# A change to a kernel

A Trainium2 kernel in Tile. Each change is traced through the code before it is run; then its result is given, and at the end why.

## The inputs

From the reference program:

~~~python
kernel_name = 'mk_sandwich_d2_jaxref_r8_be8f3e'
~~~

The reference program's inputs, by name, type and shape:

~~~text
L0_attn_x: float32 [4, 1024, 128]
L0_attn_Wqkv: float32 [384, 128]
L0_attn_Wout: float32 [128, 128]
L0_ffn_w_ln1: float32 [128]
L0_ffn_Wq: float32 [128, 1024]
L0_ffn_Wkva: float32 [128, 48]
L0_ffn_Wkvb: float32 [16, 512]
L0_ffn_Wo: float32 [1024, 128]
L0_ffn_w_ln2: float32 [128]
L0_ffn_Wgate: float32 [128, 8]
L0_ffn_expert_bias: float32 [8]
L0_ffn_Wg: float32 [8, 128, 64]
L0_ffn_Wu: float32 [8, 128, 64]
L0_ffn_Wd: float32 [8, 64, 128]
L0_ffn_sWg: float32 [1, 128, 64]
L0_ffn_sWu: float32 [1, 128, 64]
L0_ffn_sWd: float32 [1, 64, 128]
L1_attn_w_qkv: float32 [128, 384]
L1_ffn_U1: float32 [128, 32]
L1_ffn_V1: float32 [32, 512]
L1_ffn_b1: float32 [512]
L1_ffn_U2: float32 [512, 32]
L1_ffn_V2: float32 [32, 128]
L1_ffn_b2: float32 [128]
~~~

## The kernel

This version passes the check below. Parts that the changes do not touch are left out, as marked.

~~~python
import math
from collections import deque
from contextlib import ExitStack
import concourse.bass as bass
import concourse.tile as tile
from concourse import mybir
from concourse._compat import with_exitstack
from concourse.masks import make_identity
F32 = mybir.dt.float32
AF = mybir.ActivationFunctionType
ALU = mybir.AluOpType
AX = mybir.AxisListType
PSUM = bass.MemoryType.PSUM
P = 128
B, T, D = 4, 1024, 128
NT = T // P
H = 16
NG = 4
DK = 8
EPS = 1e-5
E, I = 8, 64
R = 16
NEG = -1e30
LEAST = -3e38
class Task:
    def __init__(self, gen):
        self.gen = gen
        self.done = False
    def piece(self):
        if not self.done and next(self.gen, self.gen) is self.gen:
            self.done = True
        return not self.done
    def finish(self):
        while self.piece():
            pass
@with_exitstack
def sandwich(ctx: ExitStack, tc: tile.TileContext, a: dict, out: bass.AP):
    nc = tc.nc
    ET = mybir.EngineType
    ctx.enter_context(tc.manual_schedule(engines={ET.PE, ET.Activation, ET.DVE, ET.Pool}))
    const = ctx.enter_context(tc.tile_pool(name="const", bufs=1))
    pool1 = ctx.enter_context(tc.tile_pool(name="pool1", bufs=1))
    pool2 = ctx.enter_context(tc.tile_pool(name="pool2", bufs=2))
    pool3 = ctx.enter_context(tc.tile_pool(name="pool3", bufs=3))
    pool4 = ctx.enter_context(tc.tile_pool(name="pool4", bufs=4))
    ps_s = ctx.enter_context(tc.tile_pool(name="ps_s", bufs=3, space=PSUM))
    ps_av = ctx.enter_context(tc.tile_pool(name="ps_av", bufs=1, space=PSUM))
    ps_m = ctx.enter_context(tc.tile_pool(name="ps_m", bufs=1, space=PSUM))
    def ctile(shape, name):
        return const.tile(shape, F32, tag=name, name=name)
    def load(shape, src, name):
        t = ctile(shape, name)
        nc.sync.dma_start(out=t, in_=src)
        return t
    def mtile(name):
        return ps_m.tile([P, 512], F32, tag="m", name=name)
    xs = []
    for b in range(B):
        xb = ctile([P, NT, D], f"x{b}")
# ... lines 60 to 62 left out
    wqkv_n = pool2.tile([P, 4, D], F32, tag="ta", name="wqkv_n")
# ... lines 64 to 68 left out
    stage = pool1.tile([P, 5 * 512], F32, tag="h", name="stage")
# ... lines 70 to 94 left out
    b1 = load([P, 4], a["L1_ffn_b1"].rearrange("(f p) -> p f", p=P), "b1")
    u2 = load([P, 4, 32], a["L1_ffn_U2"].rearrange("(f p) r -> p f r", p=P), "u2")
# ... lines 97 to 138 left out
    def prepare_weights():
# ... lines 140 to 164 left out
        blocks = pool1.tile([P, NG, 4, R], F32, tag="attT", name="blocks")
# ... lines 166 to 173 left out
        wqn_T = pool1.tile([P, NG, P], F32, tag="att", name="wqn_T")
        wqn = pool2.tile([P, NG, P], F32, tag="ta", name="wqn")
# ... lines 176 to 208 left out
        for s, w in ((0, w3q), (1, w3k)):
            nc.gpsimd.memset(w, 0.0)
            nc.gpsimd.tensor_copy(
                w[:, :, :, 0:DK], w3_n[:, s * D : (s + 1) * D].rearrange("p (g j d) -> p g j d", g=NG, j=4)
            )
        nc.gpsimd.tensor_copy(w3v, w3_n[:, 2 * D : 3 * D])
        nc.vector.tensor_scalar(swd, swd, 0.5, None, ALU.mult)
        yield
    def stats(src):
        mv = pool2.tile([P, NT, 2], F32, tag="mv", name="mv")
        for i in range(NT):
            st = pool3.tile([P, 6], F32, tag="st", name="st")
            nc.vector.bn_stats(st, src[:, i, :])
            nc.vector.bn_aggr(mv[:, i, :], st)
        return mv
    def inv_root(v):
        rs = pool3.tile([P, NT], F32, tag="rs", name="rs")
        nc.vector.tensor_scalar(rs, v, EPS, None, ALU.add)
        nc.gpsimd.tensor_tensor(rs, rs, minus_half, ALU.pow)
        return rs
    def spread(t):
        return t.unsqueeze(2).to_broadcast([P, NT, D])
    def normed(src, dst):
        mv = stats(src)
        rs = inv_root(mv[:, :, 1])
        nc.gpsimd.tensor_tensor(dst, src, spread(mv[:, :, 0]), ALU.subtract)
        nc.gpsimd.tensor_tensor(dst, dst, spread(rs), ALU.mult)
        return mv, rs
    def add_normed(b, y):
        t = pool2.tile([P, NT, D], F32, tag="xn", name="ynorm")
        normed(y, t)
        nc.gpsimd.tensor_tensor(xs[b], xs[b], t, ALU.add)
    def transposed(dst, src, c, weight=None, at=None):
        ps = mtile("ps_t")
        for i in range(4):
            nc.tensor.transpose(ps[:, i * P : (i + 1) * P], src[:, 4 * c + i, :], ident)
        at = 512 * c if at is None else at
        cols = slice(at, at + 512)
        if weight is None:
            nc.scalar.copy(dst[:, cols], ps)
        else:
            nc.scalar.activation(dst[:, cols], ps, AF.Copy, scale=weight)
    def new_xT(name, tag="xT"):
        return pool2.tile([P, T], F32, tag=tag, name=name)
    def normed_transposed(b, xT):
        xn = pool2.tile([P, NT, D], F32, tag="xn", name="xn")
        normed(xs[b], xn)
        yield
        for c in range(2):
            transposed(xT, xn, c)
            yield
    def project8(dst, w, g, xT, c, evacuate):
        cols = slice(512 * c, 512 * c + 512)
        ps = mtile("ps_p")
        nc.tensor.matmul(ps, lhsT=w[:, g].rearrange("p j r -> p (j r)"), rhs=xT[:, cols], start=True, stop=True)
        evacuate(dst[:, cols], ps)
    def values8(xT, w, g, evacuate):
        v = pool3.tile([P, NT, 4, 32], F32, tag="v", name="v")
        nc.gpsimd.memset(v[:, :, :, DK : DK + 1], 1.0)
        nc.gpsimd.memset(v[:, :, :, DK + 1 : 32], 0.0)
        ps = mtile("ps_v")
        for kt in range(NT):
            nc.tensor.matmul(
                ps[:, kt * 32 : (kt + 1) * 32], lhsT=xT[:, kt * P : (kt + 1) * P], rhs=w[:, 32 * g : 32 * g + 32],
                start=True, stop=True,
            )
        evacuate(v[:, :, :, 0:DK], ps[:, 0 : NT * 32].rearrange("p (t j d) -> p t j d", t=NT, j=4))
        return v
    def out_projection(attT, w, c, evacuate):
        ps = mtile("ps_o")
        n = w.shape[1]
        for i in range(4):
            tok = slice(i * P, (i + 1) * P)
            for g in range(n):
                nc.tensor.matmul(
                    ps[:, i * P : (i + 1) * P], lhsT=attT[:, g, tok], rhs=w[:, g, :], start=g == 0, stop=g == n - 1
                )
        evacuate(c, ps.rearrange("p (i e) -> p i e", i=4))
    def to_tokens(num, dst, width):
        ps = mtile("ps_a")
        for i in range(4):
            nc.tensor.transpose(ps[:, i * P : (i + 1) * P], num[:, i * P : (i + 1) * P], ident)
        ps4 = ps.rearrange("p (i j r) -> p i j r", i=4, j=4)
        rec = pool2.tile([P, 4, 4], F32, tag="rec3", name="rec3")
        nc.vector.reciprocal(rec, ps4[:, :, :, width])
        nc.vector.tensor_tensor(
            dst.rearrange("p i (j d) -> p i j d", j=4), ps4[:, :, :, 0:width],
            rec.unsqueeze(3).to_broadcast([P, 4, 4, width]), ALU.mult,
        )
    class First:
        width, has_max, scale = DK, False, 1.0
        def __init__(self, b):
            self.b = b
        def prepare(self, g):
            if g == 0:
                self.att = pool2.tile([P, NT, D], F32, tag="y", name="att1")
                self.xT = new_xT("xT1")
                self.unit = {}
                yield from normed_transposed(self.b, self.xT)
            if g % 2 == 0:
                self.qT = pool3.tile([P, 2, T], F32, tag="qT", name="qT")
                self.kT = pool2.tile([P, 2, T], F32, tag="kT", name="kT")
            qT, kT = self.qT[:, g % 2], self.kT[:, g % 2]
            scale = 1.0 / float(math.sqrt(DK))
            for c in range(2):
                project8(qT, w1q, g, self.xT, c, lambda o, i: nc.vector.tensor_scalar(o, i, scale, None, ALU.mult))
                yield
                project8(kT, w1k, g, self.xT, c, lambda o, i: nc.vector.tensor_copy(o, i))
                yield
            v = values8(self.xT, w1v, g, lambda o, i: nc.vector.tensor_copy(o, i))
            self.unit[g] = qT, kT, v
            yield
        def key_rows(self, g, pp, jj):
            qT, kT, v = self.unit[g]
            r = slice(32 * (2 * pp + jj), 32 * (2 * pp + jj) + 32)
            return qT[r], kT[r]
        def values(self, g, kt, j):
            return self.unit[g][2][:, kt, j, :]
        def clip(self, o):
            nc.vector.tensor_scalar(o, o, float(math.exp(10.0)), float(math.exp(-10.0)), ALU.min, ALU.max)
        def result(self, g, h):
            return self.att[:, 4 * h : 4 * h + 4, 32 * g : 32 * g + 32]
        def tail(self):
            b = self.b
            y = pool1.tile([P, NT, D], F32, tag="y1", name="y1")
            for c in range(2):
                attT = pool1.tile([P, 1, 512], F32, tag="attT", name="att1T")
                transposed(attT[:, 0], self.att, c, at=0)
                yield
                out_projection(attT, w1o, c, lambda c, ps: nc.vector.tensor_copy(y[:, 4 * c : 4 * c + 4, :], ps))
                yield
            add_normed(b, y)
            yield
    def roped(dst, w, w_sw, xT):
        for c in range(2):
            cols = slice(512 * c, 512 * c + 512)
            pa = mtile("pa")
            nc.tensor.matmul(pa, lhsT=w, rhs=xT[:, cols], start=True, stop=True)
            ta = pool2.tile([P, 512], F32, tag="ta", name="ta")
            nc.vector.tensor_tensor(ta, pa, cos[:, cols], ALU.mult)
            yield
            pb = mtile("pb")
            nc.tensor.matmul(pb, lhsT=w_sw, rhs=xT[:, cols], start=True, stop=True)
            tb = pool2.tile([P, 512], F32, tag="tb", name="tb")
            nc.vector.tensor_tensor(tb, pb, sin[:, cols], ALU.mult)
            nc.gpsimd.tensor_tensor(dst[:, cols], ta, tb, ALU.add)
            yield
    class Second:
        width, has_max, scale = R, True, 0.125
        def __init__(self, b):
            self.b = b
        def prepare(self, g):
            b = self.b
            if g == 0:
                self.unit = {}
                self.x0 = pool2.tile([P, NT, D], F32, tag="y", name="x0")
                mv, rs = normed(xs[b], self.x0)
                ms = pool2.tile([P, NT], F32, tag="ms", name="ms")
                nc.vector.tensor_tensor(ms, rs, rs, ALU.mult)
                nc.vector.tensor_tensor(ms, ms, mv[:, :, 1], ALU.mult)
                r2 = inv_root(ms)
                xr = pool2.tile([P, NT, D], F32, tag="xn", name="xr")
                nc.gpsimd.tensor_tensor(xr, self.x0, spread(r2), ALU.mult)
                yield
                self.xT = new_xT("xT2")
                for c in range(2):
                    transposed(self.xT, xr, c, wln1)
                    yield
                self.kT = pool2.tile([P, 2, T], F32, tag="kT", name="kT2")
                flat = lambda w: w.rearrange("p j r -> p (j r)")
                yield from roped(self.kT[:, 0], flat(wkr), flat(wkr_sw), self.xT)
                for pp in (1, 0):
                    nc.gpsimd.tensor_tensor(
                        self.kT[:, pp], self.kT[:, 0], m_row[:, pp : pp + 1].to_broadcast([P, T]), ALU.add
                    )
                yield
                self.v = pool2.tile([P, NT, 32], F32, tag="v2", name="v2l")
                nc.gpsimd.memset(self.v[:, :, R : R + 1], 1.0)
                nc.gpsimd.memset(self.v[:, :, R + 1 : 32], 0.0)
                ps = mtile("ps_v2")
                for kt in range(NT):
                    nc.tensor.matmul(
                        ps[:, kt * R : (kt + 1) * R], lhsT=self.xT[:, kt * P : (kt + 1) * P], rhs=wkva[:, 0:R],
                        start=True, stop=True,
                    )
                nc.scalar.copy(self.v[:, :, 0:R], ps[:, 0 : NT * R].rearrange("p (t c) -> p t c", t=NT))
                yield
            qT = pool3.tile([P, 2, T], F32, tag="qT", name="qT2")
            for pp in range(2):
                pair = 2 * g + pp
                yield from roped(
                    qT[:, pp], w2q[:, 2 * pair : 2 * pair + 2].rearrange("p h r -> p (h r)"),
                    wq_sw[:, 2 * pair : 2 * pair + 2].rearrange("p h r -> p (h r)"), self.xT,
                )
            self.unit[g] = qT
        def query_rows(self, g, pp, jj):
            r = slice(64 * jj, 64 * jj + 64)
            return self.unit[g][r, pp], self.kT[r, pp]
        key_rows = query_rows
        def values(self, g, kt, j):
            return self.v[:, kt, :]
        def clip(self, o):
            pass
        def negate(self, g, h, mx):
            neg = pool2.tile([P, 4, P], F32, tag="neg", name="neg")
            nc.gpsimd.memset(neg, 0.0)
            for pp in range(2):
                nc.vector.tensor_reduce(neg[:, :, R + pp : P : 64], mx[:, :, pp], AX.X, ALU.max, negate=True)
            yield
            ps = mtile("ps_n")
            for i in range(4):
                nc.tensor.transpose(ps[:, i * P : (i + 1) * P], neg[:, i, :], ident)
            qT = self.unit[g]
            cols = slice(512 * h, 512 * h + 512)
            for pp in range(2):
                nc.vector.tensor_tensor(qT[:, pp, cols], ps, qT[:, pp, cols], ALU.add)
            yield
        def result(self, g, h):
            if g == 0 and h == 0:
                self.att = pool1.tile([P, NT, H * R], F32, tag="att", name="att")
            return self.att[:, 4 * h : 4 * h + 4, 64 * g : 64 * g + 64]
        def tail(self):
            b = self.b
            x2 = self.x0
            def residual(c, ps):
                t = slice(4 * c, 4 * c + 4)
                nc.vector.tensor_tensor(x2[:, t, :], ps, x2[:, t, :], ALU.add)
            for c in range(2):
                attT = pool1.tile([P, 2, 512], F32, tag="attT", name="attT2")
                for s in range(2):
                    transposed(attT[:, s], self.att[:, :, s * P : (s + 1) * P], c, at=0)
                    yield
                out_projection(attT, w2o, c, residual)
                yield
            mv = stats(x2)
            ms = pool2.tile([P, NT], F32, tag="ms", name="ms")
            nc.vector.tensor_tensor(ms, mv[:, :, 0], mv[:, :, 0], ALU.mult)
            nc.vector.tensor_tensor(ms, ms, mv[:, :, 1], ALU.add)
            rs = inv_root(ms)
            xr = pool2.tile([P, NT, D], F32, tag="xn", name="xr2")
            nc.gpsimd.tensor_tensor(xr, x2, spread(rs), ALU.mult)
            yield
            xT = pool1.tile([P, T], F32, tag="xT4", name="xTe")
            for c in range(2):
                transposed(xT, xr, c, wln2)
                yield
            combT = []
            yield from gates(xT, combT)
            for c in range(2):
                cols = slice(512 * c, 512 * c + 512)
                h = pool1.tile([P, 5, 512], F32, tag="h", name="h")
                for pr in range(5):
                    n = P if pr < 4 else I
                    both = lambda w: w[:, 2 * pr : 2 * pr + 2].rearrange("p e i -> p (e i)")
                    pg = mtile("pg")
                    nc.tensor.matmul(
                        pg[0:n], lhsT=both(wg) if pr < 4 else swg, rhs=xT[:, cols], start=True, stop=True
                    )
                    th = pool2.tile([P, 512], F32, tag="ta", name="th")
                    nc.scalar.activation(th[0:n], pg[0:n], AF.Tanh, scale=0.5)
                    sg = pool2.tile([P, 512], F32, tag="tb", name="sg")
# ... lines 470 to 477 left out
                    else:
                        gu = pool2.tile([P, 512], F32, tag="ta", name="gu")
                        nc.vector.tensor_tensor(gu, sg, pu, ALU.mult)
                        yield
                        pc = mtile("pc")
                        nc.tensor.matmul(pc, lhsT=both(e_sel), rhs=combT[c][0:E], start=True, stop=True)
                        nc.vector.tensor_tensor(h[:, pr, :], gu, pc, ALU.mult)
                    yield
                py = mtile("py")
                for i in range(4):
                    tok = slice(i * P, (i + 1) * P)
                    for pr in range(4):
                        nc.tensor.matmul(py[:, tok], lhsT=h[:, pr, tok], rhs=wd[:, pr, :], start=pr == 0, stop=False)
                    nc.tensor.matmul(py[:, tok], lhsT=h[0:I, 4, tok], rhs=swd, start=False, stop=True)
                t = slice(4 * c, 4 * c + 4)
                nc.vector.tensor_tensor(
                    x2[:, t, :], py.rearrange("p (i e) -> p i e", i=4), x2[:, t, :], ALU.add
                )
                yield
            add_normed(b, x2)
            yield
    def gates(xT, combT):
        ps = mtile("ps_g")
        for i in range(NT):
            nc.tensor.matmul(
                ps[:, i * E : (i + 1) * E], lhsT=xT[:, i * P : (i + 1) * P], rhs=wgate, start=True, stop=True
            )
        g8 = lambda name: pool1.tile([P, NT, E], F32, tag=name, name=name)
        g1 = lambda name: pool1.tile([P, NT], F32, tag=name, name=name)
        over = lambda t: t.unsqueeze(2).to_broadcast([P, NT, E])
        lg = g8("lg")
        nc.vector.tensor_tensor(
            lg, ps[:, 0 : NT * E].rearrange("p (t e) -> p t e", t=NT),
            ebias.unsqueeze(1).to_broadcast([P, NT, E]), ALU.add,
        )
        yield
        top = g1("top")
        nc.vector.tensor_reduce(top, lg, AX.X, ALU.max)
        nc.vector.tensor_tensor(lg, lg, over(top), ALU.subtract)
        pe = g8("pe")
        nc.scalar.activation(pe, lg, AF.Exp)
        yield
        tot = g1("tot")
        nc.vector.tensor_reduce(tot, pe, AX.X, ALU.add)
        rtot = g1("rtot")
        nc.vector.reciprocal(rtot, tot)
        pr = g8("pr")
        nc.vector.tensor_tensor(pr, pe, over(rtot), ALU.mult)
        mine = pr.unsqueeze(3).to_broadcast([P, NT, E, E])
        other = pr.unsqueeze(2).to_broadcast([P, NT, E, E])
        gt = pool2.tile([P, NT, E, E], F32, tag="ta", name="gt")
        eq = pool2.tile([P, NT, E, E], F32, tag="tb", name="eq")
        nc.vector.tensor_tensor(gt, other, mine, ALU.is_gt)
        nc.vector.tensor_tensor(eq, other, mine, ALU.is_equal)
        yield
        nc.vector.tensor_tensor(eq, eq, tri.unsqueeze(1).to_broadcast([P, NT, E, E]), ALU.mult)
        nc.vector.tensor_tensor(gt, gt, eq, ALU.add)
        rank = g8("rank")
        nc.vector.tensor_reduce(rank, gt, AX.X, ALU.add)
        yield
        kept = g8("kept")
        nc.vector.tensor_scalar(kept, rank, 1.5, 0.5, ALU.is_lt, ALU.mult)
        nc.vector.tensor_tensor(kept, kept, pr, ALU.mult)
        two = g1("two")
        nc.vector.tensor_reduce(two, kept, AX.X, ALU.add)
        nc.vector.tensor_scalar(two, two, 2.0, None, ALU.mult)
        rtwo = g1("rtwo")
        nc.vector.reciprocal(rtwo, two)
        comb = g8("comb")
        nc.vector.tensor_tensor(comb, kept, over(rtwo), ALU.mult)
        yield
        for c in range(2):
            ps = mtile("ps_ct")
            for i in range(4):
                nc.tensor.transpose(ps[0:E, i * P : (i + 1) * P], comb[:, 4 * c + i, :], ident)
            combT.append(pool2.tile([33, 512], F32, tag="pT", name="combT"))
            nc.scalar.copy(combT[c][0:E], ps[0:E, :])
            yield
    class Third:
        width, has_max, scale = DK, True, float(1.0 / math.sqrt(DK))
        def __init__(self, b):
            self.b = b
        def prepare(self, g):
            if g == 0:
                self.unit = {}
                self.xT = new_xT("xT3")
                yield from normed_transposed(self.b, self.xT)
            if g % 2 == 0:
                self.qT = pool3.tile([P, 2, T], F32, tag="qT", name="qT3")
                self.kT = pool2.tile([P, 2, T], F32, tag="kT", name="kT3")
            qT, kT = self.qT[:, g % 2], self.kT[:, g % 2]
            for c in range(2):
                project8(qT, w3q, g, self.xT, c, lambda o, i: nc.scalar.copy(o, i))
                yield
                project8(
                    kT, w3k, g, self.xT, c, lambda o, i: nc.scalar.activation(o, i, AF.Identity, bias=one_row)
                )
                yield
            v = values8(self.xT, w3v, g, lambda o, i: nc.scalar.copy(o, i))
            self.unit[g] = qT, kT, v
            yield
        def query_rows(self, g, pp, jj):
            qT, kT, v = self.unit[g]
            r = slice(32 * (2 * pp + jj), 32 * (2 * pp + jj) + 32)
            return qT[r], kT[r]
        key_rows = query_rows
        def values(self, g, kt, j):
            return self.unit[g][2][:, kt, j, :]
        def clip(self, o):
            pass
        def negate(self, g, h, mx):
            neg = pool2.tile([P, 4, P], F32, tag="neg", name="neg")
            nc.gpsimd.memset(neg, 0.0)
            nc.vector.tensor_reduce(
                neg[:, :, DK:P:32], mx.rearrange("p t a j c -> p t (a j) c"), AX.X, ALU.max, negate=True
            )
            yield
            ps = mtile("ps_n")
            for i in range(4):
                nc.tensor.transpose(ps[:, i * P : (i + 1) * P], neg[:, i, :], ident)
            qT = self.unit[g][0]
            cols = slice(512 * h, 512 * h + 512)
            nc.vector.tensor_tensor(qT[:, cols], ps, qT[:, cols], ALU.add)
            yield
        def result(self, g, h):
            if g == 0 and h == 0:
                self.y = pool2.tile([P, NT, D], F32, tag="y", name="y3")
            return self.y[:, 4 * h : 4 * h + 4, 32 * g : 32 * g + 32]
        def tail(self):
            b = self.b
            add_normed(b, self.y)
            yield
            xT = pool1.tile([P, T], F32, tag="xT4", name="xT4")
            yield from normed_transposed(b, xT)
            y = pool1.tile([P, NT, D], F32, tag="y1", name="y4")
            for c in range(2):
                cols = slice(512 * c, 512 * c + 512)
                ps = mtile("ps_r")
                nc.tensor.matmul(ps[0:32, :], lhsT=u1, rhs=xT[:, cols], start=True, stop=True)
                pT = pool2.tile([33, 512], F32, tag="pT", name="pT")
                nc.scalar.copy(pT[0:32], ps[0:32, :])
                yield
                h = pool1.tile([P, 5, 512], F32, tag="h", name="h4")
                for f in range(4):
                    ph = mtile("ph")
                    nc.tensor.matmul(ph, lhsT=v1[:, f * P : (f + 1) * P], rhs=pT[0:32], start=True, stop=True)
                    nc.scalar.activation(h[:, f, :], ph, AF.Gelu_apprx_tanh, bias=b1[:, f : f + 1])
                    if f % 2:
                        yield
                pq = mtile("pq")
                for f in range(4):
                    nc.tensor.matmul(pq[0:32, :], lhsT=u2[:, f, :], rhs=h[:, f, :], start=f == 0, stop=f == 3)
                qT = pool2.tile([33, 512], F32, tag="pT", name="qT4")
                nc.gpsimd.memset(qT[32:33, :], 1.0)
                nc.scalar.copy(qT[0:32, :], pq[0:32, :])
                yield
                po = mtile("po")
                for i in range(4):
                    tok = slice(i * P, (i + 1) * P)
                    nc.tensor.matmul(po[:, tok], lhsT=qT[:, tok], rhs=v2, start=True, stop=True)
                nc.scalar.copy(y[:, 4 * c : 4 * c + 4, :], po.rearrange("p (i e) -> p i e", i=4))
                yield
            add_normed(b, y)
            nc.sync.dma_start(out=out[b].rearrange("(n p) d -> p n d", p=P), in_=xs[b])
            yield
    LAG = 2
    LEAD = 22
    EARLY = 30
    layers = [[L(b) for b in range(B)] for L in (First, Second, Third)]
    units = [(layer[b], g) for layer in layers for b in range(B) for g in range(NG)]
    prep = [Task(u.prepare(g)) for u, g in units]
    tails = {}
    urgent, behind = deque(), deque()
    behind.append(Task(prepare_weights()))
    negated = {}
    def need_tail(u):
        while u not in tails or not tails[u].done:
            behind[0].finish()
            behind.popleft()
    def need_prep(n):
        for i in range(n + 1):
            if prep[i].done:
                continue
            u, g = units[i]
            if g == 0 and i // NG > 1:
                need_tail(units[i - 2 * NG][0])
            prep[i].finish()
    def weight_tiles(n):
        u, g = units[n]
        state = {}
        for h in range(2):
            for kt in range(4 * h + 4):
                for pp in range(2):
                    yield n, h, kt, pp, state
    def max_tiles(n):
        mx = {}
        for h in range(2):
            for qt in range(4 * h, 4 * h + 4):
                for c in range(h + 1):
                    for pp in (1, 0):
                        yield n, h, qt, c, pp, mx
    def max_step(n, h, qt, c, pp, mx):
        u, g = units[n]
        need_prep(n)
        if h not in mx:
            mx[h] = pool2.tile([P, 4, 2, 2, h + 1], F32, tag=f"mx{h}", name="mx")
        w = min(512, (qt + 1) * P - 512 * c)
        ps = ps_s.tile([P, 2, 512], F32, tag="s", name="ps_q")
        for jj in range(2):
            q, k = u.query_rows(g, pp, jj)
            nc.tensor.matmul(
                ps[:, jj, 0:w], lhsT=q[:, qt * P : (qt + 1) * P], rhs=k[:, 512 * c : 512 * c + w],
                start=True, stop=True,
            )
        if c == h:
            diag = ps[:, :, w - P : w]
            nc.vector.tensor_tensor(diag, diag, cmask.unsqueeze(1).to_broadcast([P, 2, P]), ALU.add)
        nc.vector.tensor_reduce(mx[h][:, qt - 4 * h, pp, :, c], ps[:, :, 0:w], AX.X, ALU.max)
        if qt == 4 * h + 3 and c == h and pp == 0:
            negated[n, h] = Task(u.negate(g, h, mx[h]))
            urgent.append(negated[n, h])
    def products(n, h, kt, pp, state, pt, q0):
        u, g = units[n]
        last = 4 * h + 3
        if kt == 0 and pp == 0:
            state["acc"] = ps_av.tile([P, 512], F32, tag="av", name="av")
        acc = state["acc"]
        for jj in range(2):
            j = 2 * pp + jj
            nc.tensor.matmul(
                acc[32 * j : 32 * j + 32, q0:512], lhsT=u.values(g, kt, j), rhs=pt[:, jj, q0:512],
                start=kt == 0, stop=kt == last, tile_position=(0, 32 * j),
            )
        if kt == last and pp == 1:
            num = pool2.tile([P, 512], F32, tag="num", name="num")
            nc.scalar.copy(num, acc)
            def back():
                to_tokens(num, u.result(g, h), u.width)
                yield
            urgent.append(Task(back()))
            if g == NG - 1 and h == 1:
                urgent[-1].finish()
                tails[u] = Task(u.tail())
                behind.append(tails[u])
    def weight_step(n, h, kt, pp, state):
        u, g = units[n]
        need_prep(n)
        if u.has_max and not negated[n, h].done:
            negated[n, h].finish()
        q0 = max(0, kt * P - 512 * h)
        ps = ps_s.tile([P, 2, 512], F32, tag="s", name="ps_k")
        for jj in range(2):
            q, k = u.key_rows(g, pp, jj)
            nc.tensor.matmul(
                ps[:, jj, q0:512], lhsT=k[:, kt * P : (kt + 1) * P], rhs=q[:, 512 * h + q0 : 512 * h + 512],
                start=True, stop=True,
            )
        pt = pool4.tile([P, 2, 512], F32, tag="pt", name="pt")
        nc.scalar.activation(pt[:, :, q0:512], ps[:, :, q0:512], AF.Exp, scale=u.scale)
        u.clip(pt[:, :, q0:512])
        if kt >= 4 * h:
            nc.gpsimd.affine_select(
                out=pt[:, :, q0 : q0 + P], in_=pt[:, :, q0 : q0 + P], compare_op=ALU.is_ge, fill=0.0, base=0,
                pattern=[[0, 2], [1, P]], channel_multiplier=-1,
            )
        return pt, q0
    def other_step(at):
        while urgent and urgent[0].done:
            urgent.popleft()
        if urgent:
            urgent[0].piece()
            return
        for i, t in enumerate(prep):
            if not t.done:
                u, g = units[i]
                if at >= 24 * i - EARLY:
                    need_prep(i - 1)
                    before = units[i - 2 * NG][0]
                    if g == 0 and i // NG > 1 and (before not in tails or not tails[before].done):
                        break
                    t.piece()
                    return
                break
        while behind and behind[0].done:
            behind.popleft()
        if behind:
            behind[0].piece()
    weights = [w for n in range(len(units)) for w in weight_tiles(n)]
    maxima = [(24 * n + i, m) for n in range(len(units)) if units[n][0].has_max for i, m in enumerate(max_tiles(n))]
    maxima = deque(maxima)
    waiting = deque()
    for at, w in enumerate(weights):
        waiting.append((w, *weight_step(*w)))
        if maxima and maxima[0][0] <= at + LEAD:
            max_step(*maxima.popleft()[1])
        if len(waiting) > LAG:
            w, pt, q0 = waiting.popleft()
            products(*w, pt, q0)
        other_step(at)
    while waiting:
        w, pt, q0 = waiting.popleft()
        products(*w, pt, q0)
    for t in urgent:
        t.finish()
    for t in behind:
        t.finish()
_INS = [
    "L0_attn_x", "L0_attn_Wqkv", "L0_attn_Wout", "L0_ffn_w_ln1", "L0_ffn_Wq", "L0_ffn_Wkva", "L0_ffn_Wkvb",
# ... lines 786 to 789 left out
def _rope_tables(np):
    freqs = np.float32(1.0) / np.float32(100000.0) ** (np.arange(0, 32, 2, dtype=np.float32) / np.float32(32))
    ang = np.outer(freqs, np.arange(T, dtype=np.float32)).astype(np.float32)
    cos, sin = np.ones((2, 64, T), np.float32), np.zeros((2, 64, T), np.float32)
    for o in range(2):
        cos[:, 32 + o :: 2] = np.cos(ang)
        sin[:, 32 + o :: 2] = np.sin(ang) if o else -np.sin(ang)
    return cos.reshape(P, T), sin.reshape(P, T)
def kernel(**inputs):
# ... lines 799 to 805 left out
    for name, v in given.items():
        arrays[f"in_{name}_dram"] = v
        aps[name] = nc.dram_tensor(
            f"in_{name}_dram", v.shape, mybir.dt.from_np(v.dtype), kind="ExternalInput"
        ).ap()
    out = nc.dram_tensor("out_0_dram", (B, T, D), F32, kind="ExternalOutput").ap()
# ... lines 812 to 816 left out
~~~

## The check

Each version is built for the chip and then run in the instruction-level simulator with its race detector on. The run must end, and the outputs must be finite and agree with the reference within bounds. A version can fail by a data race, a semaphore race, a deadlock, NaN or inf, wrong values, a read of memory that it has not written, or a refusal by the build. The simulator fills memory that was never written with NaN and refuses most reads of bytes that still belong to an earlier tile. Tile gives a tile its slot at its first write; tiles of one tag take their slots in the order in which the code first writes them, while other ready work may be reordered; a deadlock over slots is found when the kernel is built.

## Change 1, to the kernel above

~~~diff
--- before.py
+++ after.py
@@ -26,13 +26,16 @@
     def __init__(self, gen):
         self.gen = gen
         self.done = False
-    def piece(self):
-        if not self.done and next(self.gen, self.gen) is self.gen:
+        self.ready = 0
+    def piece(self, step=0):
+        said = next(self.gen, self.gen)
+        if said is self.gen:
             self.done = True
-        return not self.done
+        else:
+            self.ready = step + 1 + (said or 0)
     def finish(self):
-        while self.piece():
-            pass
+        while not self.done:
+            self.piece()
 @with_exitstack
 def sandwich(ctx: ExitStack, tc: tile.TileContext, a: dict, out: bass.AP):
     nc = tc.nc
@@ -213,31 +216,42 @@
             )
         nc.gpsimd.tensor_copy(w3v, w3_n[:, 2 * D : 3 * D])
         nc.vector.tensor_scalar(swd, swd, 0.5, None, ALU.mult)
-        yield
-    def stats(src):
-        mv = pool2.tile([P, NT, 2], F32, tag="mv", name="mv")
+        nc.vector.tensor_scalar(u2, u2, 0.5, None, ALU.mult)
+        yield
+    def stats(src, mv):
         for i in range(NT):
             st = pool3.tile([P, 6], F32, tag="st", name="st")
             nc.vector.bn_stats(st, src[:, i, :])
             nc.vector.bn_aggr(mv[:, i, :], st)
-        return mv
+            if i % 2:
+                yield
+    def new_stats():
+        return pool4.tile([P, NT, 2], F32, tag="mv", name="mv")
     def inv_root(v):
-        rs = pool3.tile([P, NT], F32, tag="rs", name="rs")
+        rs = pool4.tile([P, NT], F32, tag="rs", name="rs")
         nc.vector.tensor_scalar(rs, v, EPS, None, ALU.add)
         nc.gpsimd.tensor_tensor(rs, rs, minus_half, ALU.pow)
         return rs
-    def spread(t):
-        return t.unsqueeze(2).to_broadcast([P, NT, D])
-    def normed(src, dst):
-        mv = stats(src)
+    def by_token(dst, src, t, op):
+        for c in range(2):
+            half = slice(4 * c, 4 * c + 4)
+            nc.gpsimd.tensor_tensor(
+                dst[:, half], src[:, half], t[:, half].unsqueeze(2).to_broadcast([P, 4, D]), op
+            )
+            yield
+    def normed(dst, src):
+        mv = new_stats()
+        yield from stats(src, mv)
         rs = inv_root(mv[:, :, 1])
-        nc.gpsimd.tensor_tensor(dst, src, spread(mv[:, :, 0]), ALU.subtract)
-        nc.gpsimd.tensor_tensor(dst, dst, spread(rs), ALU.mult)
-        return mv, rs
+        yield from by_token(dst, src, mv[:, :, 0], ALU.subtract)
+        yield from by_token(dst, dst, rs, ALU.mult)
     def add_normed(b, y):
         t = pool2.tile([P, NT, D], F32, tag="xn", name="ynorm")
-        normed(y, t)
-        nc.gpsimd.tensor_tensor(xs[b], xs[b], t, ALU.add)
+        yield from normed(t, y)
+        for c in range(2):
+            half = slice(4 * c, 4 * c + 4)
+            nc.gpsimd.tensor_tensor(xs[b][:, half], xs[b][:, half], t[:, half], ALU.add)
+            yield
     def transposed(dst, src, c, weight=None, at=None):
         ps = mtile("ps_t")
         for i in range(4):
@@ -252,8 +266,8 @@
         return pool2.tile([P, T], F32, tag=tag, name=name)
     def normed_transposed(b, xT):
         xn = pool2.tile([P, NT, D], F32, tag="xn", name="xn")
-        normed(xs[b], xn)
-        yield
+        yield from normed(xn, xs[b])
+        yield 1
         for c in range(2):
             transposed(xT, xn, c)
             yield
@@ -301,7 +315,6 @@
             self.b = b
         def prepare(self, g):
             if g == 0:
-                self.att = pool2.tile([P, NT, D], F32, tag="y", name="att1")
                 self.xT = new_xT("xT1")
                 self.unit = {}
                 yield from normed_transposed(self.b, self.xT)
@@ -327,6 +340,8 @@
         def clip(self, o):
             nc.vector.tensor_scalar(o, o, float(math.exp(10.0)), float(math.exp(-10.0)), ALU.min, ALU.max)
         def result(self, g, h):
+            if g == 0 and h == 0:
+                self.att = pool2.tile([P, NT, D], F32, tag="y", name="att1")
             return self.att[:, 4 * h : 4 * h + 4, 32 * g : 32 * g + 32]
         def tail(self):
             b = self.b
@@ -337,8 +352,7 @@
                 yield
                 out_projection(attT, w1o, c, lambda c, ps: nc.vector.tensor_copy(y[:, 4 * c : 4 * c + 4, :], ps))
                 yield
-            add_normed(b, y)
-            yield
+            yield from add_normed(b, y)
     def roped(dst, w, w_sw, xT):
         for c in range(2):
             cols = slice(512 * c, 512 * c + 512)
@@ -361,15 +375,18 @@
             b = self.b
             if g == 0:
                 self.unit = {}
-                self.x0 = pool2.tile([P, NT, D], F32, tag="y", name="x0")
-                mv, rs = normed(xs[b], self.x0)
+                mv = self.mv = new_stats()
+                yield from stats(xs[b], mv)
+                rs = self.rs = inv_root(mv[:, :, 1])
                 ms = pool2.tile([P, NT], F32, tag="ms", name="ms")
                 nc.vector.tensor_tensor(ms, rs, rs, ALU.mult)
                 nc.vector.tensor_tensor(ms, ms, mv[:, :, 1], ALU.mult)
                 r2 = inv_root(ms)
+                nc.vector.tensor_tensor(r2, r2, rs, ALU.mult)
                 xr = pool2.tile([P, NT, D], F32, tag="xn", name="xr")
-                nc.gpsimd.tensor_tensor(xr, self.x0, spread(r2), ALU.mult)
-                yield
+                yield from by_token(xr, xs[b], mv[:, :, 0], ALU.subtract)
+                yield from by_token(xr, xr, r2, ALU.mult)
+                yield 1
                 self.xT = new_xT("xT2")
                 for c in range(2):
                     transposed(self.xT, xr, c, wln1)
@@ -414,7 +431,7 @@
             nc.gpsimd.memset(neg, 0.0)
             for pp in range(2):
                 nc.vector.tensor_reduce(neg[:, :, R + pp : P : 64], mx[:, :, pp], AX.X, ALU.max, negate=True)
-            yield
+            yield 1
             ps = mtile("ps_n")
             for i in range(4):
                 nc.tensor.transpose(ps[:, i * P : (i + 1) * P], neg[:, i, :], ident)
@@ -429,7 +446,9 @@
             return self.att[:, 4 * h : 4 * h + 4, 64 * g : 64 * g + 64]
         def tail(self):
             b = self.b
-            x2 = self.x0
+            x2 = pool1.tile([P, NT, D], F32, tag="y1", name="x2")
+            yield from by_token(x2, xs[b], self.mv[:, :, 0], ALU.subtract)
+            yield from by_token(x2, x2, self.rs, ALU.mult)
             def residual(c, ps):
                 t = slice(4 * c, 4 * c + 4)
                 nc.vector.tensor_tensor(x2[:, t, :], ps, x2[:, t, :], ALU.add)
@@ -440,14 +459,15 @@
                     yield
                 out_projection(attT, w2o, c, residual)
                 yield
-            mv = stats(x2)
+            mv = new_stats()
+            yield from stats(x2, mv)
             ms = pool2.tile([P, NT], F32, tag="ms", name="ms")
             nc.vector.tensor_tensor(ms, mv[:, :, 0], mv[:, :, 0], ALU.mult)
             nc.vector.tensor_tensor(ms, ms, mv[:, :, 1], ALU.add)
             rs = inv_root(ms)
             xr = pool2.tile([P, NT, D], F32, tag="xn", name="xr2")
-            nc.gpsimd.tensor_tensor(xr, x2, spread(rs), ALU.mult)
-            yield
+            yield from by_token(xr, x2, rs, ALU.mult)
+            yield 1
             xT = pool1.tile([P, T], F32, tag="xT4", name="xTe")
             for c in range(2):
                 transposed(xT, xr, c, wln2)
@@ -494,8 +514,7 @@
                     x2[:, t, :], py.rearrange("p (i e) -> p i e", i=4), x2[:, t, :], ALU.add
                 )
                 yield
-            add_normed(b, x2)
-            yield
+            yield from add_normed(b, x2)
     def gates(xT, combT):
         ps = mtile("ps_g")
         for i in range(NT):
@@ -591,7 +610,7 @@
             nc.vector.tensor_reduce(
                 neg[:, :, DK:P:32], mx.rearrange("p t a j c -> p t (a j) c"), AX.X, ALU.max, negate=True
             )
-            yield
+            yield 1
             ps = mtile("ps_n")
             for i in range(4):
                 nc.tensor.transpose(ps[:, i * P : (i + 1) * P], neg[:, i, :], ident)
@@ -605,8 +624,8 @@
             return self.y[:, 4 * h : 4 * h + 4, 32 * g : 32 * g + 32]
         def tail(self):
             b = self.b
-            add_normed(b, self.y)
-            yield
+            yield from add_normed(b, self.y)
+            yield 1
             xT = pool1.tile([P, T], F32, tag="xT4", name="xT4")
             yield from normed_transposed(b, xT)
             y = pool1.tile([P, NT, D], F32, tag="y1", name="y4")
@@ -621,9 +640,16 @@
                 for f in range(4):
                     ph = mtile("ph")
                     nc.tensor.matmul(ph, lhsT=v1[:, f * P : (f + 1) * P], rhs=pT[0:32], start=True, stop=True)
-                    nc.scalar.activation(h[:, f, :], ph, AF.Gelu_apprx_tanh, bias=b1[:, f : f + 1])
-                    if f % 2:
-                        yield
+                    xb = pool2.tile([P, 512], F32, tag="ta", name="xb")
+                    nc.scalar.activation(xb, ph, AF.Identity, bias=b1[:, f : f + 1])
+                    sq = pool2.tile([P, 512], F32, tag="tb", name="sq")
+                    nc.scalar.activation(sq, ph, AF.Square, bias=b1[:, f : f + 1])
+                    nc.gpsimd.tensor_scalar(sq, sq, 0.044715, 1.0, ALU.mult, ALU.add)
+                    nc.gpsimd.tensor_tensor(sq, sq, xb, ALU.mult)
+                    yield 1
+                    nc.scalar.activation(sq, sq, AF.Tanh, scale=math.sqrt(2.0 / math.pi))
+                    nc.vector.scalar_tensor_tensor(h[:, f, :], sq, 1.0, xb, ALU.add, ALU.mult)
+                    yield
                 pq = mtile("pq")
                 for f in range(4):
                     nc.tensor.matmul(pq[0:32, :], lhsT=u2[:, f, :], rhs=h[:, f, :], start=f == 0, stop=f == 3)
@@ -637,12 +663,12 @@
                     nc.tensor.matmul(po[:, tok], lhsT=qT[:, tok], rhs=v2, start=True, stop=True)
                 nc.scalar.copy(y[:, 4 * c : 4 * c + 4, :], po.rearrange("p (i e) -> p i e", i=4))
                 yield
-            add_normed(b, y)
+            yield from add_normed(b, y)
             nc.sync.dma_start(out=out[b].rearrange("(n p) d -> p n d", p=P), in_=xs[b])
             yield
-    LAG = 2
+    LAG = 0
     LEAD = 22
-    EARLY = 30
+    EARLY = 32
     layers = [[L(b) for b in range(B)] for L in (First, Second, Third)]
     units = [(layer[b], g) for layer in layers for b in range(B) for g in range(NG)]
     prep = [Task(u.prepare(g)) for u, g in units]
@@ -662,13 +688,6 @@
             if g == 0 and i // NG > 1:
                 need_tail(units[i - 2 * NG][0])
             prep[i].finish()
-    def weight_tiles(n):
-        u, g = units[n]
-        state = {}
-        for h in range(2):
-            for kt in range(4 * h + 4):
-                for pp in range(2):
-                    yield n, h, kt, pp, state
     def max_tiles(n):
         mx = {}
         for h in range(2):
@@ -696,42 +715,42 @@
         if qt == 4 * h + 3 and c == h and pp == 0:
             negated[n, h] = Task(u.negate(g, h, mx[h]))
             urgent.append(negated[n, h])
-    def products(n, h, kt, pp, state, pt, q0):
+    def products(n, h, kt, state, pts, q0):
         u, g = units[n]
         last = 4 * h + 3
-        if kt == 0 and pp == 0:
+        if kt == 0:
             state["acc"] = ps_av.tile([P, 512], F32, tag="av", name="av")
         acc = state["acc"]
-        for jj in range(2):
-            j = 2 * pp + jj
+        for j in range(4):
             nc.tensor.matmul(
-                acc[32 * j : 32 * j + 32, q0:512], lhsT=u.values(g, kt, j), rhs=pt[:, jj, q0:512],
+                acc[32 * j : 32 * j + 32, q0:512], lhsT=u.values(g, kt, j), rhs=pts[j // 2][:, j % 2, q0:512],
                 start=kt == 0, stop=kt == last, tile_position=(0, 32 * j),
             )
-        if kt == last and pp == 1:
+        if kt == last:
             num = pool2.tile([P, 512], F32, tag="num", name="num")
             nc.scalar.copy(num, acc)
             def back():
+                yield 1
                 to_tokens(num, u.result(g, h), u.width)
-                yield
             urgent.append(Task(back()))
             if g == NG - 1 and h == 1:
                 urgent[-1].finish()
                 tails[u] = Task(u.tail())
                 behind.append(tails[u])
-    def weight_step(n, h, kt, pp, state):
+    def scores(n, h, kt, pps):
         u, g = units[n]
-        need_prep(n)
-        if u.has_max and not negated[n, h].done:
-            negated[n, h].finish()
         q0 = max(0, kt * P - 512 * h)
-        ps = ps_s.tile([P, 2, 512], F32, tag="s", name="ps_k")
-        for jj in range(2):
-            q, k = u.key_rows(g, pp, jj)
-            nc.tensor.matmul(
-                ps[:, jj, q0:512], lhsT=k[:, kt * P : (kt + 1) * P], rhs=q[:, 512 * h + q0 : 512 * h + 512],
-                start=True, stop=True,
-            )
+        tiles = [ps_s.tile([P, 2, 512], F32, tag="s", name="ps_k") for pp in pps]
+        for pp, ps in zip(pps, tiles):
+            for jj in range(2):
+                q, k = u.key_rows(g, pp, jj)
+                nc.tensor.matmul(
+                    ps[:, jj, q0:512], lhsT=k[:, kt * P : (kt + 1) * P], rhs=q[:, 512 * h + q0 : 512 * h + 512],
+                    start=True, stop=True,
+                )
+        return tiles, q0
+    def weigh(n, h, kt, ps, q0):
+        u, g = units[n]
         pt = pool4.tile([P, 2, 512], F32, tag="pt", name="pt")
         nc.scalar.activation(pt[:, :, q0:512], ps[:, :, q0:512], AF.Exp, scale=u.scale)
         u.clip(pt[:, :, q0:512])
@@ -740,43 +759,74 @@
                 out=pt[:, :, q0 : q0 + P], in_=pt[:, :, q0 : q0 + P], compare_op=ALU.is_ge, fill=0.0, base=0,
                 pattern=[[0, 2], [1, P]], channel_multiplier=-1,
             )
-        return pt, q0
-    def other_step(at):
+        return pt
+    def run_first(at):
         while urgent and urgent[0].done:
             urgent.popleft()
-        if urgent:
-            urgent[0].piece()
-            return
-        for i, t in enumerate(prep):
-            if not t.done:
-                u, g = units[i]
-                if at >= 24 * i - EARLY:
-                    need_prep(i - 1)
-                    before = units[i - 2 * NG][0]
-                    if g == 0 and i // NG > 1 and (before not in tails or not tails[before].done):
-                        break
-                    t.piece()
-                    return
-                break
+        for t in urgent:
+            if not t.done and t.ready <= at:
+                t.piece(at)
+                return True
+        i = next((i for i, t in enumerate(prep) if not t.done), None)
+        if i is None or at < 24 * i - (EARLY if i % NG else EARLY + 18) or prep[i].ready > at:
+            return False
+        if i % NG == 0 and i // NG > 1:
+            before = units[i - 2 * NG][0]
+            if before not in tails or not tails[before].done:
+                return False
+        prep[i].piece(at)
+        return True
+    def run_behind(at):
         while behind and behind[0].done:
             behind.popleft()
-        if behind:
-            behind[0].piece()
-    weights = [w for n in range(len(units)) for w in weight_tiles(n)]
-    maxima = [(24 * n + i, m) for n in range(len(units)) if units[n][0].has_max for i, m in enumerate(max_tiles(n))]
-    maxima = deque(maxima)
+        if behind and behind[0].ready <= at:
+            behind[0].piece(at)
+    maxima = deque(
+        (24 * n + i, m) for n in range(len(units)) if units[n][0].has_max for i, m in enumerate(max_tiles(n))
+    )
     waiting = deque()
-    for at, w in enumerate(weights):
-        waiting.append((w, *weight_step(*w)))
-        if maxima and maxima[0][0] <= at + LEAD:
-            max_step(*maxima.popleft()[1])
+    def next_products():
         if len(waiting) > LAG:
-            w, pt, q0 = waiting.popleft()
-            products(*w, pt, q0)
-        other_step(at)
+            products(*waiting.popleft())
+    at = 0
+    for n, (u, g) in enumerate(units):
+        need_prep(n)
+        for h in range(2):
+            if u.has_max and not negated[n, h].done:
+                negated[n, h].finish()
+            state = {}
+            for kt in range(4 * h + 4):
+                if not u.has_max:
+                    (a0, a1), q0 = scores(n, h, kt, (0, 1))
+                    done = run_first(at)
+                    pts = [weigh(n, h, kt, ps, q0) for ps in (a0, a1)]
+                    next_products()
+                    if not done:
+                        run_behind(at)
+                    for _ in range(2):
+                        at += 1
+                        if maxima and maxima[0][0] <= at + LEAD:
+                            max_step(*maxima.popleft()[1])
+                else:
+                    pts = []
+                    for pp in range(2):
+                        (ps,), q0 = scores(n, h, kt, (pp,))
+                        pts.append(weigh(n, h, kt, ps, q0))
+                        done = False
+                        if u.width == R:
+                            done = run_first(at)
+                        if maxima and maxima[0][0] <= at + LEAD:
+                            max_step(*maxima.popleft()[1])
+                        if pp == 0:
+                            next_products()
+                        if u.width != R:
+                            done = run_first(at)
+                        if u.width == R or not done or pp == 1:
+                            run_behind(at)
+                        at += 1
+                waiting.append((n, h, kt, state, pts, q0))
     while waiting:
-        w, pt, q0 = waiting.popleft()
-        products(*w, pt, q0)
+        products(*waiting.popleft())
     for t in urgent:
         t.finish()
     for t in behind:
~~~

### Trace

1. Hunks in order.
- `Task`: a `ready` step; `piece` stores the yielded delay.
- `prepare_weights`: `u2` halved. `stats`, `normed` and `add_normed` become generators; tags mv and rs move to pool4; `by_token` works in halves.
- `normed_transposed`: `yield from`.
- `First`: `att1` (tag y) is allocated in `result`.
- `Second.prepare`: `x0` removed, `self.mv` and `self.rs` kept, `r2` multiplied by `rs`.
- `negate`: `yield 1`.
- `Second.tail`: `x2` rebuilt in tag y1.
- `Third.tail`: Gelu written out through tags ta and tb.
- LAG 0, EARLY 32.
- `products`: four matmuls per kt. `scores` and `weigh` split.
- New `run_first`, `run_behind` and main loop.

2. Arithmetic.
- `xr` = (x−mean)·r2·rs, the same as x0·r2.
- `x2` = (x−mean)·rs. `xs[b]` changes only in the tails, so it is unchanged between Second's prepare and Second's tail.
- Gelu: sq = (x²·0.044715+1)·x = x+0.044715x³. Then h = (tanh(√(2/π)·sq)+1)·x, twice the gelu, and the halved `u2` restores the factor.
- The GpSimd operands `sq` and `xb` are SBUF. ScalarE reads the PSUM tile `ph`, which is legal.

3. PSUM and pt. `ps_s` is 3×2 banks, with 1 for av and 1 for m: 8, unchanged. First holds `a0` and `a1`; both are read by `weigh` before `max_step` takes its tiles. `waiting.append` comes after `next_products`, so at most the 2 previous and 2 current pt tiles are live, which matches pool4's 4. Each j writes its own quadrant of `acc` with `start=kt == 0`, as the Trainium skill page "PSUM — Partial Sum Buffer" allows for groups in different quadrants. Each `mtile` is read within its own piece.

4. Rates. Each listed engine runs in emission order under `manual_schedule`, so a tag that needs more live tiles than it has bufs blocks a queue.
- First: `at` rises by 2 per kt and, forced finishes aside, at most one piece runs per kt, so at most 12 pieces per unit and 48 per batch.
- Prepare g=0 yields 4+2+2+1+2+4+1 = 16 times, plus the closing piece. Other g take 6 pieces. `back` takes 2 pieces, twice per unit.
- Demand is 17+18+16 = 51 per batch, above 48, so `behind` advances rarely. First's tail needs about 15 pieces.

5. Does tag y (2 slots) overflow? `att1(2)` is first written in unit 8, and needs the readers of `att1(0)` in tail 0 emitted before it. Prep 8 has `i // NG` = 2, so both `run_first` and `need_prep` require the tail of `units[0]` done. `need_tail` finishes `behind` in order, `prepare_weights` first. Tail 0 is registered during unit 4 kt 0, in time. The same gate covers `y3`.

6. Can `need_tail` meet an empty deque? `max_step` for unit 16 fires when 384 ≤ at+22, that is at 362, inside unit 15. It calls `need_prep(16)`, which needs the tail of unit 8's layer, First(2), registered at 288. Unit 20 needs First(3) at 458, registered at 384. Unit 32 needs Second(2) at 746, registered at 672. All are present.

7. Is `xs[b]` final when read? Second(0) follows First(2)'s tail, hence First(0)'s by deque order. Second(3) follows Second(1)'s tail, queued after First(3)'s. Third(3) follows Third(1)'s tail likewise. `negated[16,0]` is made at tile index 7, at ≈ 369, and h=1 at index 23, at ≈ 385, before use at 384 and 392.

8. Tags xn, ta, tb, y1. xn can have one tile from a prep and one from a tail. A forced `finish` of a tail allocates further xn tiles one after another in the free slot. In the Gelu `xb` and `sq` live across `yield 1`, while Third's prepare uses neither tag. Tails run one at a time, so y1 has a single user.

9. Long-lived `self.mv` and `self.rs`, 4 slots each. Second(b)'s pair lives from prep until the start of its tail.
- Prep of Second(b+2) starts only once tail b is done, so at most two long-lived pairs exist.
- In prep of Second(b+1): rs(b), rs(b+1) and `r2` make 3.
- When tail b starts, it reads mv(b) and rs(b) in its first four pieces, then allocates short-lived ones.
- Between the write of mv(b) and its last read, more than four mv tiles are written: for b=0, First(3)'s tail, Second(1)'s prep; for b=1, tail 0 twice, then prep 2. If slots come from a free pool, the peak of 3 fits. The slot is given at first write from the tag's free slots, so the live count decides.
- For strict rotation the count would be: after rs(1) come r2(1), two in tail 0, and rs(2) as the fourth, written from about at 24·24−50 = 526, while tail 1 starts at 576. The Trainium skill does not say which of the free slots is picked, and only the live count follows from the printed lines: rs(1), rs(2), r2(2) = 3.

10. qT (3 slots) in Second, one tile per unit. Prep i starts at 24i−32, which is 16 steps into unit i−2. The live tiles are i−2, i−1, i: 3. For g=0 prep starts at 24i−50, two steps before the end of unit i−3, but qT is written only after about 19 pieces, by which time unit i−3 is emitted.

11. kT (2 slots), xT and v.
- First and Third allocate kT per pair of units. Prep i (even, g=2) writes at 24i−32 or later, when the pair i−2,i−1 is live and the pair i−4,i−3 is finished.
- For g=0 the write comes after 12 pieces from 24i−50 or later, so no earlier than unit i−2.
- Second to Third: kT2(3) lives over units 28–31, kT3 for unit 32 is the second tile. Prep 34 starts at 784, in unit 32.
- Prep 16 writes kT2 in unit 14 or later, with only pair 14,15 live.
- v (3 slots): for g > 0, v(i) is written by the fifth piece, at 24i−28 or later, when the last `products` of unit i−3, emitted at kt 0 of unit i−2, is past; for g=0 it is written by the sixteenth piece from 24i−50 or later, which is also past it.
- xT: preps run in order, so two tiles at most.

12. att (1 slot, pool1). `att(b+1)` is first written by `back` for g=0, h=0: `products` for kt 3 is emitted at step 8 of the unit, and `to_tokens` at about step 10–11, on VectorE. The readers of `att(b)` in tail b must be emitted earlier.
- The tail is registered at step 0, pp 0, before `run_behind`, and for `u.width == R` `run_behind` runs every step.
- Pieces 1–4 are `by_token`; 5 and 6 transposes; 7 projection; 8 and 9 the last transposes, at step 8.
- This holds if tail b is at the head of `behind`. Tail b−1 had 96 steps for about 70 pieces, and was forced by prep b+1's gate. First(3)'s tail had unit 16 onward. Step 8 precedes step 10.
- For b=3, Third writes tag y instead.

13. `num` (2 slots): `back` is urgent and done within a few steps. SBUF growth is 160 bytes a partition, and the total cannot be formed. Lines of `prepare_weights`, `tail` and `kernel` are partly left out; `u2` is halved once, before any Third tail.

14. No fault is certain. The riskiest places are the single att slot, closed by the unconditional `run_behind` under `u.width == R` with about two steps of margin, and `self.rs` held across a batch, closed by the pool4 allocation and the tail gate in `run_first`. A miscount in either would show as a slot deadlock at build. The forecast is a pass.

Verdict before the run: it passes the check (chance of passing: 62 in 100).

### Result

The version passed the check.

## Why change 1 passed

A near version deadlocked:

~~~text
DeadlockException: Deadlock detected!
Tile pt_4991 (needed by I-4992, InstActivation from kernel.py::755) is waiting for a slot of tag 'pt' (without tag= or offset=, a tile's tag is its name) of pool 'pool4' (bufs=4); all of that tag's slots are held by pt_4937, pt_4941, pt_4961, pt_4975.
Tile pb_5002 (needed by I-5003, InstMatmult from kernel.py::365) is waiting for a slot of tag 'm' of pool 'ps_m' (bufs=1); all of that tag's slots are held by pa_4998.
If the tiles on a line above must be live at the same time, raise bufs= for their tag or give some of them another tag.
  line 862, in kernel: with tile.TileContext(nc) as tc:
~~~

From that version to this one:

~~~diff
--- before.py
+++ after.py
@@ -667,5 +667,5 @@
             nc.sync.dma_start(out=out[b].rearrange("(n p) d -> p n d", p=P), in_=xs[b])
             yield
-    LAG = 1
+    LAG = 0
     LEAD = 22
     EARLY = 32
~~~

The tightest place is tag `pt` in `pool4` (bufs=4). The rule comes from the code and the message: a `pt` slot frees only when the matmuls of `products` have read it, and `manual_schedule` keeps each listed engine in the written order.

`waiting.append` follows `next_products()`, so with `LAG = 0` only one kt (2 tiles) is waiting when `weigh` runs. First holds 2+2 = 4 tiles, and Second and Third hold 2+1 = 3. No Exp needs a slot that only a `products` written later can free.

With `LAG = 1` two kt wait, holding 4 tiles: pt_4937, pt_4941, pt_4961 and pt_4975. The fifth, pt_4991, needs a `products` written later. In Second, `run_first` and `max_step` (with `need_prep`) stand between `weigh` and `next_products()`.

The likely cycle, whose middle links the message does not name:
- I-4992 waits for the `pt` slot.
- GpSimd's `affine_select` waits for I-4992, with the `memset(neg, 0.0)` of `negate` behind it.
- VectorE's reduce into `neg` waits for that memset, with the reader of pa_4998 behind it.
- I-5003 waits for the single `m` slot.
- The `products` that would free `pt` sit behind I-5003 on TensorE.

That deadlock was found at build, so no program existed. This version on a chip: not run.

The trace in hindsight. The forecast was right. Step 3 decided it with 2+2 `pt` tiles in 4 slots, yet step 14 ranked `att` and `self.rs` as riskiest.

Step 4, "17+18+16 = 51": the last `back` of a batch is run by `urgent[-1].finish()`, so it is 17+18+14 = 49.

Step 9, "more than four mv tiles are written": it is 2 for b=0 and 3 for the other batches. Step 9 also dates rs(2) "from about at 24·24−50 = 526", which is too early: prep 24 is gated on Second's tail 0, which starts at 480 and needs more than 50 pieces at one per step. The write still comes before 576.

The result settles step 9's doubt about strict rotation of `rs` slots, step 12's margin on `att` and step 13's SBUF fit. Step 13's "halved once" follows from the printed lines: the new line stands outside any loop, and `prepare_weights` is queued as one `Task`.

To carry over. When a change under `manual_schedule` moves a pipeline lag or groups several tiles per queued entry, count the tag's live tiles at each first write against `bufs`. If the count exceeds it, check whether anything written before the freeing reader on its engine depends on the blocked instruction.
